# A change to a kernel

A Trainium2 kernel in raw Bass. Each change is traced through the code before it is run; then its result is given, and at the end why.

## The kernel

This version passes the check below. Parts that the changes do not touch are left out, as marked.

~~~python
from contextlib import ExitStack
import numpy as np
import concourse.bass as bass
from concourse import mybir
from concourse.alu_op_type import AluOpType as ALU
ACT = mybir.ActivationFunctionType
AX = mybir.AxisListType.X
F32 = mybir.dt.float32
I32 = mybir.dt.int32
BF16 = mybir.dt.bfloat16
P = 128
D = 128
H = 4
HD = D // H
GT = 4
CT = P // H
EPS = 1e-5
SLOPE = 0.2
BIG = 1e30
def sizes(n_nodes, n_edges):
    node_tiles = -(-(n_nodes + P + 1) // P)
    node_tiles += node_tiles % 2
    unit = P * P
    return node_tiles, -(-n_edges // unit) * P
def build(nc, A, n_nodes, n_edges):
    NT, ET = sizes(n_nodes, n_edges)
    NP = NT * P
    EP = ET * P
    G = ET // GT
    C = ET // CT
    ST = ET // P
    SL = ST * P
    assert G % 4 == 0 and G >= 12 and ET * H == C * P and C % GT == 0 and NP <= 2 * ET * H and 7 * SL <= NP
    def dram(name, shape, dt=F32):
        return nc.dram_tensor(name, shape, dt, kind="Internal").ap()
    qv_table = dram("qv_table", (NP, 2 * D))
    k_table = dram("k_table", (NP, D))
    skip_table = dram("skip_table", (NP, D))
    hs_table = dram("hs_table", (NP, D + H))
    ed_table = dram("ed_table", (NP, 3 * H), BF16)
    gathered = dram("gathered", (G, P, GT * D))
    rows_out = dram("rows_out", (ET * H, P))
    rows_in = dram("rows_in", (ET * H, P))
    with ExitStack() as ctx:
        def sb(name, shape, dt=F32):
            return ctx.enter_context(nc.sbuf_tensor(name, shape, dt))
        phase_sems = []
        def sem(name):
            phase_sems.append(nc.alloc_semaphore(name=name))
            return phase_sems[-1]
        def phase(program, *args):
# ... lines 52 to 54 left out
            phase_sems.clear()
        def sems(name, n):
            return [sem(f"{name}{i}") for i in range(n)]
        X = sb("X", [P, NT, D])
        SUM = sb("SUM", [P, NP])
        W = sb("W", [P, 2 * ET * H])
        W1, W2 = W[:, 0:ET * H], W[:, ET * H:2 * ET * H]
        REL = sb("REL", [P, ET])
        SRC = sb("SRC", [P, ET], I32)
        SCR = sb("SCR", [P, 9472])
        ident = sb("ident", [P, P])
        ident_b = sb("ident_b", [P, P], BF16)
        iota_row = sb("iota_row", [P, P])
        psum = [ctx.enter_context(nc.psum_tensor(f"bank{i}", [P, 512], F32)) for i in range(8)]
        class Carve:
            def __init__(self):
                self.at = 0
            def __call__(self, n):
                self.at += n
                assert self.at <= SCR.shape[1], self.at
                return SCR[:, self.at - n:self.at]
        def chained(eng, s):
            count = [0]
            def link(ins):
                count[0] += 1
                ins.then_inc(s, 1)
                eng.wait_ge(s, count[0])
            return link
        def wait(eng, s, value):
            if not isinstance(value, int) or value > 0:
                eng.wait_ge(s, value)
        def done(eng, s, i, k, each=1, less=0):
            n = len(s)
            wait(eng, s[k % n], (i * (4 // n) + k // n + 1) * each - less)
        def loop(eng, n, body):
            body(0)
            if n > 1:
                with eng.Fori(1, n) as i:
                    body(i)
        def loop_ahead(eng, n, body):
            body(0, False)
            with eng.Fori(1, n - 1) as i:
                body(i, False)
            body(n - 1, True)
        def window_starts(eng, engine, first, i):
            return nc.values_load_multi_w_load_instructions(first[0:1, bass.ds(i * 4 * GT, 4 * GT)], engines=[engine],
                                                            min_val=0, max_val=n_nodes,
                                                            skip_runtime_bounds_check_because="every dst is a node, or the padding's row")[1]
        def cols(t, start, n):
            return t[:, bass.ds(start, n)]
        def setup():
# ... lines 106 to 112 left out
                def _(sp):
                    sp.dma_start(SRC[:, :], A["src_tiles"]).then_inc(s_load, 16)
                    sp.dma_start(dst_i, A["dst_tiles"]).then_inc(s_load, 16)
                    sp.dma_start(first_i, A["tile_first"].partition_broadcast(P)).then_inc(s_load, 16)
                    for c in range(2):
                        ts = slice(c * NT // 2, (c + 1) * NT // 2)
                        sp.dma_start(X[:, ts, :], A["x"].rearrange("(t p) d -> p t d", p=P)[:, ts, :]).then_inc(s_load, 16)
                    sp.wait_ge(s_load, 5 * 16)
                @block.gpsimd
                def _(pool):
                    pool.memset(ident[:, :], 0.0).then_inc(s_const, 1)
                    pool.iota(iota_i, pattern=[[1, P]], base=0, channel_multiplier=0).then_inc(s_iota, 1)
                    pool.wait_ge(s_const, 1)
                    pool.affine_select(out=ident[:, :], in_=ident[:, :], compare_op=ALU.not_equal, fill=1.0,
                                       base=0, pattern=[[-1, P]], channel_multiplier=1).then_inc(s_const, 1)
                @block.vector
                def _(dve):
                    link = chained(dve, s_chain)
                    dve.wait_ge(s_iota, 1)
                    link(nc.vector.tensor_copy(iota_row[:, :], iota_i))
                    dve.wait_ge(s_const, 2)
                    link(nc.vector.tensor_copy(ident_b[:, :], ident[:, :]))
                    dve.wait_ge(s_load, 5 * 16)
                    link(nc.vector.tensor_tensor(REL[:, :], dst_i, first_i, ALU.subtract))
        def moments(link, st, mean, dev, var, s_var):
            link(nc.vector.tensor_tensor(mean, st[:, :, 1], st[:, :, 4], ALU.add))
            link(nc.vector.tensor_scalar(mean, mean, 0.5, None, ALU.mult))
            link(nc.vector.tensor_tensor(dev, st[:, :, 1], st[:, :, 4], ALU.subtract))
            link(nc.vector.tensor_scalar(dev, dev, 0.5, None, ALU.mult))
            link(nc.vector.tensor_tensor(dev, dev, dev, ALU.mult))
            link(nc.vector.tensor_tensor(var, st[:, :, 2], st[:, :, 5], ALU.add))
            link(nc.vector.tensor_scalar(var, var, 1.0 / D, EPS, ALU.mult, ALU.add))
            nc.vector.tensor_tensor(var, var, dev, ALU.add).then_inc(s_var, 1)
        def norm_stats(name, stats, scale_out, shift_out, tmp):
            s_stats, s_chain, s_var, s_std = (sem(f"{name}_{x}") for x in ("stats", "chain", "var", "std"))
            st = stats.rearrange("p (t k) -> p t k", k=6)
            with nc.Block() as block:
                @block.vector
                def _(dve):
                    link = chained(dve, s_chain)
                    def step_dve(i):
                        for k in range(2):
                            t = bass.ds(i * 2 + k, 1)
                            nc.vector.bn_stats(st[:, t, :].rearrange("p a k -> p (a k)"),
                                               X[:, t, :].rearrange("p a d -> p (a d)")).then_inc(s_stats, 1)
                    loop(dve, NT // 2, step_dve)
                    dve.wait_ge(s_stats, NT)
                    mean, dev, var = tmp[:, 0:NT], tmp[:, NT:2 * NT], tmp[:, 2 * NT:3 * NT]
                    moments(link, st, mean, dev, var, s_var)
                    dve.wait_ge(s_std, 1)
                    link(nc.vector.reciprocal(scale_out, var))
                    link(nc.vector.scalar_tensor_tensor(shift_out, mean, -1.0, scale_out, ALU.mult, ALU.mult))
                @block.scalar
                def _(act):
                    act.wait_ge(s_var, 1)
                    var = tmp[:, 2 * NT:3 * NT]
                    nc.scalar.activation(var, var, ACT.Sqrt).then_inc(s_std, 1)
        def node_tables(layer):
            name = f"t{layer}"
            width = 4 * D if layer == 0 else 2 * D
            carve = Carve()
            stats, tmp = carve(6 * NT), carve(3 * NT)
            scale, shift = carve(NT), carve(NT)
            weights, extra = carve(width), carve(width)
            h, hT = ([carve(D) for _ in range(2)] for _ in range(2))
            out = [carve(4 * D if layer == 0 else D + H) for _ in range(2)]
            prod = carve(2 * D)
            norm_stats(f"n{layer}", stats, scale, shift, tmp)
            s_w = sem(f"{name}_weights")
            s_h, s_T, s_hT, s_mm, s_out, s_stored, s_free = (
                sems(f"{name}_{x}", 2) for x in ("h", "T", "hT", "mm", "out", "stored", "free"))
            s_prod = sem(f"{name}_prod")
            if layer == 0:
                loads = [(weights[:, n * D:(n + 1) * D], A[w]) for n, w in enumerate(("Wq", "Wv", "Wk", "Ws"))]
                loads += [(extra[:, n * D:(n + 1) * D], A[b].partition_broadcast(P)) for n, b in enumerate(("bq", "bv", "bk", "bs"))]
                stores = lambda rows, o: [(qv_table[rows, :], o[:, 0:2 * D]), (k_table[rows, :], o[:, 2 * D:3 * D]),
                                          (skip_table[rows, :], o[:, 3 * D:4 * D])]
            else:
                loads = [(weights[:, n * D:(n + 1) * D], A[w]) for n, w in enumerate(("W_src_T", "W_dst_T"))]
                loads += [(extra[:, n * D:(n + 1) * D], A[b].rearrange("h d -> (h d)").partition_broadcast(P)) for n, b in enumerate(("attn_src", "attn_dst"))]
                stores = lambda rows, o: [(hs_table[rows, :], o[:, 0:D + H])]
                e_dst, split = carve(NT * H), carve(NT * H * 3 // 2)
                parts = split.bitcast(BF16).rearrange("p (t q h) -> p t q h", q=3, h=H)
                s_split, s_parts = sem(f"{name}_split"), sem(f"{name}_parts")
            each = 16 * (3 if layer == 0 else 1)
            with nc.Block() as block:
                @block.sync
                def _(sp):
                    for to, of in loads:
                        sp.dma_start(to, of).then_inc(s_w, 16)
                    def step_sp(i):
                        for s in range(2):
                            wait(sp, s_out[s], i + 1)
                            for to, of in stores(bass.ds((i * 2 + s) * P, P), out[s]):
                                sp.dma_start(to, of).then_inc(s_stored[s], 16)
                    loop(sp, NT // 2, step_sp)
                    for s in range(2):
                        sp.wait_ge(s_stored[s], NT // 2 * each)
                    if layer == 1:
                        sp.wait_ge(s_split, 5)
                        sp.dma_start(ed_table.rearrange("(t p) n -> p t n", p=P), parts.rearrange("p t q h -> p t (q h)")).then_inc(s_parts, 16)
                        sp.wait_ge(s_parts, 16)
                @block.scalar
                def _(act):
                    def step_act(i):
                        for s in range(2):
                            t = i * 2 + s
                            wait(act, s_T[s], i)
                            nc.scalar.activation(h[s], X[:, bass.ds(t, 1), :].rearrange("p a d -> p (a d)"),
                                                 ACT.Relu, bias=cols(shift, t, 1), scale=cols(scale, t, 1)).then_inc(s_h[s], 1)
                        for s in range(2):
                            wait(act, s_T[s], i + 1)
                            wait(act, s_mm[s], i)
                            nc.scalar.copy(hT[s], psum[s][:, 0:D]).then_inc(s_hT[s], 1)
                    loop(act, NT // 2, step_act)
                @block.tensor
                def _(pe):
                    pe.wait_ge(s_w, len(loads) * 16)
                    def step_pe(i):
                        for s in range(2):
                            wait(pe, s_h[s], i + 1)
                            wait(pe, s_hT[s], i)
                            nc.tensor.transpose(psum[s][:, 0:D], h[s], ident[:, :]).then_inc(s_T[s], 1)
                        for s in range(2):
                            wait(pe, s_hT[s], i + 1)
                            wait(pe, s_free[s], i)
                            nc.tensor.matmul(psum[2 + s][:, 0:width], hT[s], weights, start=True, stop=True).then_inc(s_mm[s], 1)
                    loop(pe, NT // 2, step_pe)
                @block.vector
                def _(dve):
                    dve.wait_ge(s_w, len(loads) * 16)
                    def step_dve(i):
                        for s in range(2):
                            bank, o = psum[2 + s], out[s]
                            wait(dve, s_mm[s], i + 1)
                            wait(dve, s_stored[s], i * each)
                            if layer == 0:
                                nc.vector.tensor_tensor(o, bank[:, :], extra, ALU.add).then_inc(s_out[s], 1)
                                wait(dve, s_out[s], i + 1)
                                dve.sem_inc(s_free[s], 1)
                            else:
                                at = X[:, bass.ds(i * 2 + s, 1), :].rearrange("p a d -> p (a d)")
                                nc.vector.tensor_copy(o[:, 0:D], bank[:, 0:D])
                                nc.vector.tensor_tensor(at, at, bank[:, D:2 * D], ALU.add)
                                wait(dve, s_out[1 - s], i + s)
                                nc.vector.tensor_tensor(prod, bank[:, 0:2 * D], extra, ALU.mult).then_inc(s_free[s], 1)
                                wait(dve, s_free[s], i + 1)
                                by_head = prod.rearrange("p (a d) -> p a d", d=HD)
                                nc.vector.tensor_reduce(cols(e_dst, (i * 2 + s) * H, H), by_head[:, H:2 * H, :], AX, ALU.add)
                                nc.vector.tensor_reduce(o[:, D:D + H], by_head[:, 0:H, :], AX, ALU.add).then_inc(s_out[s], 1)
                    loop(dve, NT // 2, step_dve)
                    if layer == 1:
                        dve.wait_ge(s_out[1], NT // 2)
                        left = e_dst.rearrange("p (t h) -> p t h", h=H)
                        for q in range(3):
                            nc.vector.tensor_copy(parts[:, :, q, :], left).then_inc(s_split, 1)
                            if q < 2:
                                dve.wait_ge(s_split, 2 * q + 1)
                                nc.vector.tensor_tensor(left, left, parts[:, :, q, :], ALU.subtract).then_inc(s_split, 1)
                                dve.wait_ge(s_split, 2 * q + 2)
        def pass_a(layer):
# ... lines 274 to 276 left out
            win = D if layer == 0 else 3 * H
            hot_dt, eye = (F32, ident) if layer == 0 else (BF16, ident_b)
            table = qv_table if layer == 0 else hs_table
            wtable = k_table if layer == 0 else ed_table
            carve = Carve()
            got = [carve(GT * row) for _ in range(4)]
            def carve_hot(n):
                return carve(n) if layer == 0 else carve(n // 2).bitcast(BF16)
# ... lines 285 to 387 left out
                    def step_pe(i, last):
                        for k in range(4):
                            if not (last and k == 3):
                                transposes(i, k + 1)
                            side(i, k)
# ... lines 393 to 427 left out
                    def step_dve(i, last):
                        for k in range(4):
                            if not (last and k == 3):
                                one_hots(i, k + 1)
                            logits(i, k)
# ... lines 433 to 435 left out
            s_stage, s_T, s_copied = (sem(f"{name}_{x}") for x in ("stage", "T", "copied"))
            with nc.Block() as block:
                @block.scalar
                def _(act):
                    def step_act(i):
                        wait(act, s_T, i)
                        nc.scalar.copy(stage, cols(src, i * GT * P, GT * P)).then_inc(s_stage, 1)
                    loop(act, C // GT, step_act)
                @block.tensor
                def _(pe):
                    def step_pe(i):
                        wait(pe, s_stage, i + 1)
                        wait(pe, s_copied, i)
                        for j in range(GT):
                            last = nc.tensor.transpose(psum[0][:, j * P:(j + 1) * P], stage[:, j * P:(j + 1) * P], ident[:, :])
                        last.then_inc(s_T, 1)
                    loop(pe, C // GT, step_pe)
                @block.vector
                def _(dve):
                    def step_dve(i):
                        wait(dve, s_T, i + 1)
                        nc.vector.tensor_copy(cols(dst, i * GT * P, GT * P), psum[0][:, :]).then_inc(s_copied, 1)
                    loop(dve, C // GT, step_dve)
# ... lines 459 to 549 left out
                def _(act):
                    for h in range(H):
                        act.wait_ge(s_sub, h + 1)
                        nc.scalar.activation(heads[:, h, :], heads[:, h, :], ACT.Exp, scale=scale).then_inc(s_exp, 1)
# ... lines 554 to 565 left out
        def pass_b(layer):
# ... lines 567 to 579 left out
            s_add, s_zero = (sem(f"{name}_{x}") for x in ("add", "zero"))
# ... lines 581 to 585 left out
            with nc.Block() as block:
# ... lines 587 to 612 left out
                    def step_act(i, last):
                        for k in range(4):
                            if not (last and k == 3):
                                distances(i, k + 1)
                            done(act, s_apart, i, k)
                            done(act, s_sum, i, k - 2)
                            nc.scalar.activation(onehot[k % 2], apart[k % 2], ACT.Relu, scale=-1.0, bias=1.0).then_inc(s_hot[k % 2], 1)
                    loop_ahead(act, G // 4, step_act)
                @block.gpsimd
                def _(pool):
                    def step_pool(i):
                        for k in range(4):
                            done(pool, s_kept, i, k, 16)
                            done(pool, s_read, i, k - 2, 1 + layer)
                            nc.gpsimd.tensor_tensor(by_head(msg[k % 2]), by_head(kept[k]), weights_of(W1, i, k), ALU.mult).then_inc(s_msg[k], 1)
                    loop(pool, G // 4, step_pool)
# ... lines 629 to 654 left out
                def _(dve):
# ... lines 656 to 658 left out
                    def halves(t, n):
                        return by_head(t[:, n * GT * D // 2:(n + 1) * GT * D // 2])
# ... lines 661 to 679 left out
                    if layer == 1:
                        for k in range(2):
                            for step, n in between:
                                step(0, k, n)
                    def step_dve(i, last):
                        starts = window_starts(dve, mybir.EngineType.DVE, first, i)
                        for k in range(4):
                            done(dve, s_sum, i, k)
                            for j, (step, n) in enumerate(between):
                                add(i, k, j, starts)
                                if layer == 1 and not (last and k >= 2):
                                    step(i, k + 2, n)
                    loop_ahead(dve, G // 4, step_dve)
        def sums_to_rows(name, onto_x):
            carve = Carve()
            stage = [carve(P) for _ in range(2)]
            s_stage, s_T, s_copied = (sems(f"{name}_{x}", 2) for x in ("stage", "T", "copied"))
            with nc.Block() as block:
                @block.scalar
                def _(act):
                    def step_act(i):
                        for s in range(2):
                            wait(act, s_T[s], i)
                            nc.scalar.copy(stage[s], cols(SUM, (i * 2 + s) * P, P)).then_inc(s_stage[s], 1)
                    loop(act, NT // 2, step_act)
                @block.tensor
                def _(pe):
                    def step_pe(i):
                        for s in range(2):
                            wait(pe, s_stage[s], i + 1)
                            wait(pe, s_copied[s], i)
                            nc.tensor.transpose(psum[s][:, 0:P], stage[s], ident[:, :]).then_inc(s_T[s], 1)
                    loop(pe, NT // 2, step_pe)
                @block.vector
                def _(dve):
                    def step_dve(i):
                        for s in range(2):
                            wait(dve, s_T[s], i + 1)
                            if onto_x:
                                x = X[:, bass.ds(i * 2 + s, 1), :].rearrange("p a d -> p (a d)")
                                nc.vector.tensor_tensor(x, x, psum[s][:, 0:P], ALU.add).then_inc(s_copied[s], 1)
                            else:
                                nc.vector.tensor_copy(cols(SUM, (i * 2 + s) * P, P), psum[s][:, 0:P]).then_inc(s_copied[s], 1)
                    loop(dve, NT // 2, step_dve)
        def gate_and_norm():
            chunk_tiles = max(n for n in range(1, NT + 1) if NT % n == 0 and n * D <= SCR.shape[1] // 2)
            carve = Carve()
            tmp = carve(chunk_tiles * D)
            wg, gamma, beta = carve(3 * D), carve(D), carve(D)
            z, dev, var, mean = carve(NT), carve(NT), carve(NT), carve(NT)
            stats = carve(6 * NT)
            alpha, neg_bg = carve(1), carve(1)
            skip = W[:, 0:NP]
            s_load, s_chain, s_z, s_e, s_stats, s_var, s_std = (sem(f"g_{x}") for x in ("load", "chain", "z", "e", "stats", "var", "std"))
            t3 = lambda t: t.rearrange("p (t d) -> p t d", d=D)
            with nc.Block() as block:
                @block.sync
                def _(sp):
                    sp.dma_start(t3(skip), skip_table.rearrange("(t p) d -> p t d", p=P)).then_inc(s_load, 16)
                    for to, of in ((wg, A["Wg"].rearrange("n a -> (n a)")), (gamma, A["gamma"]), (beta, A["beta"]), (alpha, A["alpha"]), (neg_bg, A["bg"])):
                        sp.dma_start(to, of.partition_broadcast(P)).then_inc(s_load, 16)
                    sp.wait_ge(s_load, 6 * 16)
                @block.scalar
                def _(act):
                    act.wait_ge(s_z, 1)
                    nc.scalar.activation(z, z, ACT.Exp, scale=-1.0).then_inc(s_e, 1)
                    act.wait_ge(s_var, 1)
                    nc.scalar.activation(var, var, ACT.Sqrt).then_inc(s_std, 1)
                @block.vector
                def _(dve):
                    link, v = chained(dve, s_chain), nc.vector
                    over = lambda row, n: row.unsqueeze(1).broadcast_to([P, n, D])
                    spread = lambda col, n: col.unsqueeze(2).broadcast_to([P, n, D])
                    dve.wait_ge(s_load, 6 * 16)
                    for c in range(NT // chunk_tiles):
                        n = chunk_tiles
                        sl, ts = slice(c * n * D, (c + 1) * n * D), slice(c * n, (c + 1) * n)
                        sk, agg = skip[:, sl], SUM[:, sl]
                        link(v.tensor_tensor(t3(tmp), t3(sk), over(wg[:, 0:D], n), ALU.mult))
                        link(v.tensor_reduce(z[:, ts], t3(tmp), AX, ALU.add))
                        link(v.tensor_tensor(t3(tmp), t3(agg), over(wg[:, D:2 * D], n), ALU.mult))
                        link(v.tensor_reduce(var[:, ts], t3(tmp), AX, ALU.add))
                        link(v.tensor_tensor(sk, sk, agg, ALU.subtract))
                        link(v.tensor_tensor(t3(tmp), t3(sk), over(wg[:, 2 * D:3 * D], n), ALU.mult))
                        link(v.tensor_reduce(dev[:, ts], t3(tmp), AX, ALU.add))
                    link(v.tensor_tensor(z, z, var, ALU.add))
                    link(v.scalar_tensor_tensor(z, z, neg_bg, dev, ALU.add, ALU.add))
                    dve.sem_inc(s_z, 1)
                    dve.wait_ge(s_e, 1)
                    link(v.tensor_scalar(z, z, 1.0, None, ALU.add))
                    link(v.reciprocal(z, z))
                    link(v.tensor_tensor(t3(skip), t3(skip), spread(z, NT), ALU.mult))
                    link(v.tensor_tensor(SUM[:, :], SUM[:, :], skip, ALU.add))
                    st = stats.rearrange("p (t k) -> p t k", k=6)
                    for t in range(NT):
                        v.bn_stats(stats[:, 6 * t:6 * t + 6], SUM[:, t * D:(t + 1) * D]).then_inc(s_stats, 1)
                    dve.wait_ge(s_stats, NT)
                    moments(link, st, mean, dev, var, s_var)
                    dve.wait_ge(s_std, 1)
                    link(v.reciprocal(var, var))
                    link(v.tensor_tensor(t3(SUM[:, :]), t3(SUM[:, :]), spread(mean, NT), ALU.subtract))
                    link(v.tensor_tensor(t3(SUM[:, :]), t3(SUM[:, :]), spread(var, NT), ALU.mult))
                    link(v.tensor_tensor(t3(SUM[:, :]), t3(SUM[:, :]), over(gamma, NT), ALU.mult))
                    link(v.tensor_tensor(t3(SUM[:, :]), t3(SUM[:, :]), over(beta, NT), ALU.add))
                    link(v.tensor_scalar(skip, SUM[:, :], 0.0, alpha, ALU.min, ALU.mult))
                    link(v.scalar_tensor_tensor(SUM[:, :], SUM[:, :], 0.0, skip, ALU.max, ALU.add))
                    flat = X[:, :, :].rearrange("p t d -> p (t d)")
                    link(v.tensor_tensor(flat, flat, SUM[:, :], ALU.add))
        def store():
            s_stored = sem("o_stored")
            whole, rest = n_nodes // P, n_nodes % P
            with nc.Block() as block:
                @block.sync
                def _(sp):
                    sp.dma_start(A["out"][0:whole * P, :].rearrange("(t p) d -> p t d", p=P), X[:, 0:whole, :]).then_inc(s_stored, 16)
                    if rest:
                        sp.dma_start(A["out"][whole * P:n_nodes, :], X[0:rest, whole, :]).then_inc(s_stored, 16)
                    sp.wait_ge(s_stored, 16 * (2 if rest else 1))
        phase(setup)
        phase(node_tables, 0)
# ... lines 800 to 811 left out
def kernel(x, src, dst, edge_attr_128, L0_gnn_Wq, L0_gnn_bq, L0_gnn_Wk, L0_gnn_bk, L0_gnn_Wv, L0_gnn_bv,
# ... lines 813 to 817 left out
    NT, ET = sizes(n_nodes, n_edges)
# ... lines 819 to 842 left out
    ins, A = {}, {}
    for name, a in arrays.items():
        a = np.ascontiguousarray(a)
        ins[f"in_{name}"] = a
        A[name] = nc.dram_tensor(f"in_{name}", a.shape, mybir.dt.from_np(a.dtype), kind="ExternalInput").ap()
    A["out"] = nc.dram_tensor("out", (n_nodes, D), F32, kind="ExternalOutput").ap()
# ... lines 849 to 852 left out
~~~

## The check

Each version is built for the chip and then run in the instruction-level simulator with its race detector on. The run must end, and the outputs must be finite and agree with the reference within bounds. A version can fail by a data race, a semaphore race, a deadlock, NaN or inf, wrong values, a read of memory that it has not written, or a refusal by the build. The simulator fills memory that was never written with NaN and refuses most reads of bytes that still belong to an earlier tile. The race detector takes semaphore waits and drains, with what follows from them, as order. Queue order serves between TensorE's matmuls and transposes, except in the row-tile case below; on another engine it does not order a compute instruction's write after an earlier compute instruction's read, whatever the distance. It also counts as data races, when nothing orders them, two engines on one PSUM bank and 32-partition quadrant, reads included; two matmuls from different row tiles of one tiling mode into one bank and quadrant; and two Pool instructions in which different Q7 cores both read or both write the same 16 partitions, the cores being counted from each operand's start partition. A wait on an engine's compute instruction covers its earlier compute instructions. Most reads of SBUF or PSUM bytes last written under another tensor's name are refused, padding included.

## Change 1, to the kernel above

~~~diff
--- before.py
+++ after.py
@@ -13,13 +13,14 @@
 H = 4
 HD = D // H
 GT = 4
+NS = 4
 CT = P // H
 EPS = 1e-5
 SLOPE = 0.2
 BIG = 1e30
 def sizes(n_nodes, n_edges):
     node_tiles = -(-(n_nodes + P + 1) // P)
-    node_tiles += node_tiles % 2
+    node_tiles += -node_tiles % NS
     unit = P * P
     return node_tiles, -(-n_edges // unit) * P
 def build(nc, A, n_nodes, n_edges):
@@ -30,12 +31,11 @@
     C = ET // CT
     ST = ET // P
     SL = ST * P
-    assert G % 4 == 0 and G >= 12 and ET * H == C * P and C % GT == 0 and NP <= 2 * ET * H and 7 * SL <= NP
+    assert G % 4 == 0 and G >= 12 and ET * H == C * P and C % GT == 0 and NP + NT <= 2 * ET * H and 7 * SL <= NP
     def dram(name, shape, dt=F32):
         return nc.dram_tensor(name, shape, dt, kind="Internal").ap()
     qv_table = dram("qv_table", (NP, 2 * D))
-    k_table = dram("k_table", (NP, D))
-    skip_table = dram("skip_table", (NP, D))
+    ks_table = dram("ks_table", (NP, 2 * D))
     hs_table = dram("hs_table", (NP, D + H))
     ed_table = dram("ed_table", (NP, 3 * H), BF16)
     gathered = dram("gathered", (G, P, GT * D))
@@ -60,6 +60,7 @@
         W = sb("W", [P, 2 * ET * H])
         W1, W2 = W[:, 0:ET * H], W[:, ET * H:2 * ET * H]
         REL = sb("REL", [P, ET])
+        z_agg = W[:, NP:NP + NT]
         SRC = sb("SRC", [P, ET], I32)
         SCR = sb("SCR", [P, 9472])
         ident = sb("ident", [P, P])
@@ -93,8 +94,9 @@
                     body(i)
         def loop_ahead(eng, n, body):
             body(0, False)
-            with eng.Fori(1, n - 1) as i:
-                body(i, False)
+            if n > 2:
+                with eng.Fori(1, n - 1) as i:
+                    body(i, False)
             body(n - 1, True)
         def window_starts(eng, engine, first, i):
             return nc.values_load_multi_w_load_instructions(first[0:1, bass.ds(i * 4 * GT, 4 * GT)], engines=[engine],
@@ -174,19 +176,18 @@
             stats, tmp = carve(6 * NT), carve(3 * NT)
             scale, shift = carve(NT), carve(NT)
             weights, extra = carve(width), carve(width)
-            h, hT = ([carve(D) for _ in range(2)] for _ in range(2))
-            out = [carve(4 * D if layer == 0 else D + H) for _ in range(2)]
+            h, hT = ([carve(D) for _ in range(NS)] for _ in range(2))
+            out = [carve(4 * D if layer == 0 else D + H) for _ in range(NS)]
             prod = carve(2 * D)
             norm_stats(f"n{layer}", stats, scale, shift, tmp)
             s_w = sem(f"{name}_weights")
             s_h, s_T, s_hT, s_mm, s_out, s_stored, s_free = (
-                sems(f"{name}_{x}", 2) for x in ("h", "T", "hT", "mm", "out", "stored", "free"))
+                sems(f"{name}_{x}", NS) for x in ("h", "T", "hT", "mm", "out", "stored", "free"))
             s_prod = sem(f"{name}_prod")
             if layer == 0:
                 loads = [(weights[:, n * D:(n + 1) * D], A[w]) for n, w in enumerate(("Wq", "Wv", "Wk", "Ws"))]
                 loads += [(extra[:, n * D:(n + 1) * D], A[b].partition_broadcast(P)) for n, b in enumerate(("bq", "bv", "bk", "bs"))]
-                stores = lambda rows, o: [(qv_table[rows, :], o[:, 0:2 * D]), (k_table[rows, :], o[:, 2 * D:3 * D]),
-                                          (skip_table[rows, :], o[:, 3 * D:4 * D])]
+                stores = lambda rows, o: [(qv_table[rows, :], o[:, 0:2 * D]), (ks_table[rows, :], o[:, 2 * D:4 * D])]
             else:
                 loads = [(weights[:, n * D:(n + 1) * D], A[w]) for n, w in enumerate(("W_src_T", "W_dst_T"))]
                 loads += [(extra[:, n * D:(n + 1) * D], A[b].rearrange("h d -> (h d)").partition_broadcast(P)) for n, b in enumerate(("attn_src", "attn_dst"))]
@@ -194,56 +195,60 @@
                 e_dst, split = carve(NT * H), carve(NT * H * 3 // 2)
                 parts = split.bitcast(BF16).rearrange("p (t q h) -> p t q h", q=3, h=H)
                 s_split, s_parts = sem(f"{name}_split"), sem(f"{name}_parts")
-            each = 16 * (3 if layer == 0 else 1)
+            each = 16 * (2 if layer == 0 else 1)
             with nc.Block() as block:
                 @block.sync
                 def _(sp):
                     for to, of in loads:
                         sp.dma_start(to, of).then_inc(s_w, 16)
                     def step_sp(i):
-                        for s in range(2):
+                        for s in range(NS):
                             wait(sp, s_out[s], i + 1)
-                            for to, of in stores(bass.ds((i * 2 + s) * P, P), out[s]):
+                            for to, of in stores(bass.ds((i * NS + s) * P, P), out[s]):
                                 sp.dma_start(to, of).then_inc(s_stored[s], 16)
-                    loop(sp, NT // 2, step_sp)
-                    for s in range(2):
-                        sp.wait_ge(s_stored[s], NT // 2 * each)
+                    loop(sp, NT // NS, step_sp)
+                    for s in range(NS):
+                        sp.wait_ge(s_stored[s], NT // NS * each)
                     if layer == 1:
                         sp.wait_ge(s_split, 5)
                         sp.dma_start(ed_table.rearrange("(t p) n -> p t n", p=P), parts.rearrange("p t q h -> p t (q h)")).then_inc(s_parts, 16)
                         sp.wait_ge(s_parts, 16)
                 @block.scalar
                 def _(act):
-                    def step_act(i):
-                        for s in range(2):
-                            t = i * 2 + s
-                            wait(act, s_T[s], i)
-                            nc.scalar.activation(h[s], X[:, bass.ds(t, 1), :].rearrange("p a d -> p (a d)"),
-                                                 ACT.Relu, bias=cols(shift, t, 1), scale=cols(scale, t, 1)).then_inc(s_h[s], 1)
-                        for s in range(2):
+                    def normalise(t, s):
+                        nc.scalar.activation(h[s], X[:, bass.ds(t, 1), :].rearrange("p a d -> p (a d)"),
+                                             ACT.Relu, bias=cols(shift, t, 1), scale=cols(scale, t, 1)).then_inc(s_h[s], 1)
+                    for s in range(NS):
+                        normalise(s, s)
+                    def step_act(i, last):
+                        for s in range(NS):
                             wait(act, s_T[s], i + 1)
                             wait(act, s_mm[s], i)
                             nc.scalar.copy(hT[s], psum[s][:, 0:D]).then_inc(s_hT[s], 1)
-                    loop(act, NT // 2, step_act)
+                            if not last:
+                                normalise((i + 1) * NS + s, s)
+                    loop_ahead(act, NT // NS, step_act)
                 @block.tensor
                 def _(pe):
                     pe.wait_ge(s_w, len(loads) * 16)
-                    def step_pe(i):
-                        for s in range(2):
-                            wait(pe, s_h[s], i + 1)
-                            wait(pe, s_hT[s], i)
-                            nc.tensor.transpose(psum[s][:, 0:D], h[s], ident[:, :]).then_inc(s_T[s], 1)
-                        for s in range(2):
+                    for s in range(NS):
+                        pe.wait_ge(s_h[s], 1)
+                        nc.tensor.transpose(psum[s][:, 0:D], h[s], ident[:, :]).then_inc(s_T[s], 1)
+                    def step_pe(i, last):
+                        for s in range(NS):
                             wait(pe, s_hT[s], i + 1)
+                            if not last:
+                                wait(pe, s_h[s], i + 2)
+                                nc.tensor.transpose(psum[s][:, 0:D], h[s], ident[:, :]).then_inc(s_T[s], 1)
                             wait(pe, s_free[s], i)
-                            nc.tensor.matmul(psum[2 + s][:, 0:width], hT[s], weights, start=True, stop=True).then_inc(s_mm[s], 1)
-                    loop(pe, NT // 2, step_pe)
+                            nc.tensor.matmul(psum[NS + s][:, 0:width], hT[s], weights, start=True, stop=True).then_inc(s_mm[s], 1)
+                    loop_ahead(pe, NT // NS, step_pe)
                 @block.vector
                 def _(dve):
                     dve.wait_ge(s_w, len(loads) * 16)
                     def step_dve(i):
-                        for s in range(2):
-                            bank, o = psum[2 + s], out[s]
+                        for s in range(NS):
+                            bank, o = psum[NS + s], out[s]
                             wait(dve, s_mm[s], i + 1)
                             wait(dve, s_stored[s], i * each)
                             if layer == 0:
@@ -251,18 +256,18 @@
                                 wait(dve, s_out[s], i + 1)
                                 dve.sem_inc(s_free[s], 1)
                             else:
-                                at = X[:, bass.ds(i * 2 + s, 1), :].rearrange("p a d -> p (a d)")
+                                at = X[:, bass.ds(i * NS + s, 1), :].rearrange("p a d -> p (a d)")
                                 nc.vector.tensor_copy(o[:, 0:D], bank[:, 0:D])
                                 nc.vector.tensor_tensor(at, at, bank[:, D:2 * D], ALU.add)
-                                wait(dve, s_out[1 - s], i + s)
+                                wait(dve, s_out[s - 1], i + (s > 0))
                                 nc.vector.tensor_tensor(prod, bank[:, 0:2 * D], extra, ALU.mult).then_inc(s_free[s], 1)
                                 wait(dve, s_free[s], i + 1)
                                 by_head = prod.rearrange("p (a d) -> p a d", d=HD)
-                                nc.vector.tensor_reduce(cols(e_dst, (i * 2 + s) * H, H), by_head[:, H:2 * H, :], AX, ALU.add)
+                                nc.vector.tensor_reduce(cols(e_dst, (i * NS + s) * H, H), by_head[:, H:2 * H, :], AX, ALU.add)
                                 nc.vector.tensor_reduce(o[:, D:D + H], by_head[:, 0:H, :], AX, ALU.add).then_inc(s_out[s], 1)
-                    loop(dve, NT // 2, step_dve)
+                    loop(dve, NT // NS, step_dve)
                     if layer == 1:
-                        dve.wait_ge(s_out[1], NT // 2)
+                        dve.wait_ge(s_out[NS - 1], NT // NS)
                         left = e_dst.rearrange("p (t h) -> p t h", h=H)
                         for q in range(3):
                             nc.vector.tensor_copy(parts[:, :, q, :], left).then_inc(s_split, 1)
@@ -277,7 +282,7 @@
             win = D if layer == 0 else 3 * H
             hot_dt, eye = (F32, ident) if layer == 0 else (BF16, ident_b)
             table = qv_table if layer == 0 else hs_table
-            wtable = k_table if layer == 0 else ed_table
+            wtable = ks_table[:, 0:D] if layer == 0 else ed_table
             carve = Carve()
             got = [carve(GT * row) for _ in range(4)]
             def carve_hot(n):
@@ -692,99 +697,164 @@
                     loop_ahead(dve, G // 4, step_dve)
         def sums_to_rows(name, onto_x):
             carve = Carve()
-            stage = [carve(P) for _ in range(2)]
-            s_stage, s_T, s_copied = (sems(f"{name}_{x}", 2) for x in ("stage", "T", "copied"))
+            stage = [carve(P) for _ in range(NS)]
+            wg2, wg3, wg_agg = carve(1), carve(1), carve(1)
+            s_wg, s_diff = sem(f"{name}_wg"), sem(f"{name}_diff")
+            s_stage, s_T, s_copied = (sems(f"{name}_{x}", NS) for x in ("stage", "T", "copied"))
             with nc.Block() as block:
+                if not onto_x:
+                    @block.sync
+                    def _(sp):
+                        for n, to in ((1, wg2), (2, wg3)):
+                            sp.dma_start(to, A["Wg"][n * D:(n + 1) * D, :]).then_inc(s_wg, 16)
+                        sp.wait_ge(s_wg, 2 * 16)
                 @block.scalar
                 def _(act):
                     def step_act(i):
-                        for s in range(2):
+                        for s in range(NS):
                             wait(act, s_T[s], i)
-                            nc.scalar.copy(stage[s], cols(SUM, (i * 2 + s) * P, P)).then_inc(s_stage[s], 1)
-                    loop(act, NT // 2, step_act)
+                            nc.scalar.copy(stage[s], cols(SUM, (i * NS + s) * P, P)).then_inc(s_stage[s], 1)
+                    loop(act, NT // NS, step_act)
                 @block.tensor
                 def _(pe):
+                    if not onto_x:
+                        pe.wait_ge(s_diff, 1)
                     def step_pe(i):
-                        for s in range(2):
+                        for s in range(NS):
                             wait(pe, s_stage[s], i + 1)
                             wait(pe, s_copied[s], i)
+                            if not onto_x:
+                                nc.tensor.matmul(psum[s][:, P:P + 1], stage[s], wg_agg, start=True, stop=True)
                             nc.tensor.transpose(psum[s][:, 0:P], stage[s], ident[:, :]).then_inc(s_T[s], 1)
-                    loop(pe, NT // 2, step_pe)
+                    loop(pe, NT // NS, step_pe)
                 @block.vector
                 def _(dve):
+                    if not onto_x:
+                        dve.wait_ge(s_wg, 2 * 16)
+                        nc.vector.tensor_tensor(wg_agg, wg2, wg3, ALU.subtract).then_inc(s_diff, 1)
                     def step_dve(i):
-                        for s in range(2):
+                        for s in range(NS):
                             wait(dve, s_T[s], i + 1)
                             if onto_x:
-                                x = X[:, bass.ds(i * 2 + s, 1), :].rearrange("p a d -> p (a d)")
+                                x = X[:, bass.ds(i * NS + s, 1), :].rearrange("p a d -> p (a d)")
                                 nc.vector.tensor_tensor(x, x, psum[s][:, 0:P], ALU.add).then_inc(s_copied[s], 1)
                             else:
-                                nc.vector.tensor_copy(cols(SUM, (i * 2 + s) * P, P), psum[s][:, 0:P]).then_inc(s_copied[s], 1)
-                    loop(dve, NT // 2, step_dve)
+                                nc.vector.tensor_copy(cols(z_agg, i * NS + s, 1), psum[s][:, P:P + 1])
+                                nc.vector.tensor_copy(cols(SUM, (i * NS + s) * P, P), psum[s][:, 0:P]).then_inc(s_copied[s], 1)
+                    loop(dve, NT // NS, step_dve)
         def gate_and_norm():
-            chunk_tiles = max(n for n in range(1, NT + 1) if NT % n == 0 and n * D <= SCR.shape[1] // 2)
+            n = max(n for n in range(1, NT) if NT % n == 0 and 2 * n * D <= SCR.shape[1] * 2 // 3)
+            CH = NT // n
+            U = max(u for u in range(1, 6) if n % u == 0)
             carve = Carve()
-            tmp = carve(chunk_tiles * D)
+            tmp = [carve(n * D) for _ in range(2)]
             wg, gamma, beta = carve(3 * D), carve(D), carve(D)
-            z, dev, var, mean = carve(NT), carve(NT), carve(NT), carve(NT)
+            z, dev, var, mean, scale, shift = (carve(NT) for _ in range(6))
             stats = carve(6 * NT)
             alpha, neg_bg = carve(1), carve(1)
             skip = W[:, 0:NP]
-            s_load, s_chain, s_z, s_e, s_stats, s_var, s_std = (sem(f"g_{x}") for x in ("load", "chain", "z", "e", "stats", "var", "std"))
+            s_load, s_chain, s_wg, s_prod, s_dot, s_diff, s_z, s_e, s_var, s_std, s_affine, s_norm, s_scaled, s_rst, s_x = (
+                sem(f"g_{x}") for x in ("load", "chain", "wg", "prod", "dot", "diff", "z", "e", "var", "std",
+                                        "affine", "norm", "scaled", "rst", "x"))
+            s_stats = sem("g_stats")
             t3 = lambda t: t.rearrange("p (t d) -> p t d", d=D)
+            over = lambda row: row.unsqueeze(1).broadcast_to([P, n, D])
+            spread = lambda col: col.unsqueeze(2).broadcast_to([P, n, D])
+            tiles = lambda c: slice(c * n, (c + 1) * n)
+            columns = lambda c: slice(c * n * D, (c + 1) * n * D)
             with nc.Block() as block:
                 @block.sync
                 def _(sp):
-                    sp.dma_start(t3(skip), skip_table.rearrange("(t p) d -> p t d", p=P)).then_inc(s_load, 16)
                     for to, of in ((wg, A["Wg"].rearrange("n a -> (n a)")), (gamma, A["gamma"]), (beta, A["beta"]), (alpha, A["alpha"]), (neg_bg, A["bg"])):
                         sp.dma_start(to, of.partition_broadcast(P)).then_inc(s_load, 16)
+                    sp.dma_start(t3(skip), ks_table[:, D:2 * D].rearrange("(t p) d -> p t d", p=P)).then_inc(s_load, 16)
                     sp.wait_ge(s_load, 6 * 16)
+                @block.gpsimd
+                def _(pool):
+                    pt = nc.gpsimd.tensor_tensor
+                    wg_skip = wg[:, 0:D]
+                    def front(c):
+                        if c >= 2:
+                            pool.wait_ge(s_dot, c - 1)
+                        pt(t3(tmp[c % 2]), t3(skip[:, columns(c)]), over(wg_skip), ALU.mult).then_inc(s_prod, 1)
+                        pool.wait_ge(s_prod, c + 1)
+                        pt(skip[:, columns(c)], skip[:, columns(c)], SUM[:, columns(c)], ALU.subtract).then_inc(s_diff, 1)
+                    def scaled(c):
+                        rows = t3(SUM[:, columns(c)])
+                        pool.wait_ge(s_norm, (c + 1) * n)
+                        pt(rows, rows, over(gamma), ALU.mult).then_inc(s_scaled, 1)
+                    def onto_x(c):
+                        rows = SUM[:, columns(c)]
+                        pool.wait_ge(s_rst, c + 1)
+                        x = X[:, tiles(c), :].rearrange("p t d -> p (t d)")
+                        pt(x, x, rows, ALU.add).then_inc(s_x, 1)
+                    pool.wait_ge(s_wg, 1)
+                    front(0)
+                    front(1)
+                    for c in range(CH):
+                        scaled(c)
+                        if c + 2 < CH:
+                            front(c + 2)
+                        onto_x(c)
                 @block.scalar
                 def _(act):
-                    act.wait_ge(s_z, 1)
-                    nc.scalar.activation(z, z, ACT.Exp, scale=-1.0).then_inc(s_e, 1)
-                    act.wait_ge(s_var, 1)
-                    nc.scalar.activation(var, var, ACT.Sqrt).then_inc(s_std, 1)
+                    def gate(c):
+                        act.wait_ge(s_z, c + 1)
+                        nc.scalar.activation(z[:, tiles(c)], z[:, tiles(c)], ACT.Exp, scale=-1.0).then_inc(s_e, 1)
+                    gate(0)
+                    for c in range(CH):
+                        if c + 1 < CH:
+                            gate(c + 1)
+                        act.wait_ge(s_var, c + 1)
+                        nc.scalar.activation(var[:, tiles(c)], var[:, tiles(c)], ACT.Sqrt).then_inc(s_std, 1)
+                        act.wait_ge(s_affine, c + 1)
+                        with act.Fori(c * n // U, (c + 1) * n // U) as i:
+                            for j in range(U):
+                                t = i * U + j
+                                rows = cols(SUM, t * D, D)
+                                nc.scalar.activation(rows, rows, ACT.Identity, bias=cols(shift, t, 1), scale=cols(scale, t, 1)).then_inc(s_norm, 1)
                 @block.vector
                 def _(dve):
                     link, v = chained(dve, s_chain), nc.vector
-                    over = lambda row, n: row.unsqueeze(1).broadcast_to([P, n, D])
-                    spread = lambda col, n: col.unsqueeze(2).broadcast_to([P, n, D])
                     dve.wait_ge(s_load, 6 * 16)
-                    for c in range(NT // chunk_tiles):
-                        n = chunk_tiles
-                        sl, ts = slice(c * n * D, (c + 1) * n * D), slice(c * n, (c + 1) * n)
-                        sk, agg = skip[:, sl], SUM[:, sl]
-                        link(v.tensor_tensor(t3(tmp), t3(sk), over(wg[:, 0:D], n), ALU.mult))
-                        link(v.tensor_reduce(z[:, ts], t3(tmp), AX, ALU.add))
-                        link(v.tensor_tensor(t3(tmp), t3(agg), over(wg[:, D:2 * D], n), ALU.mult))
-                        link(v.tensor_reduce(var[:, ts], t3(tmp), AX, ALU.add))
-                        link(v.tensor_tensor(sk, sk, agg, ALU.subtract))
-                        link(v.tensor_tensor(t3(tmp), t3(sk), over(wg[:, 2 * D:3 * D], n), ALU.mult))
-                        link(v.tensor_reduce(dev[:, ts], t3(tmp), AX, ALU.add))
-                    link(v.tensor_tensor(z, z, var, ALU.add))
-                    link(v.scalar_tensor_tensor(z, z, neg_bg, dev, ALU.add, ALU.add))
-                    dve.sem_inc(s_z, 1)
-                    dve.wait_ge(s_e, 1)
-                    link(v.tensor_scalar(z, z, 1.0, None, ALU.add))
-                    link(v.reciprocal(z, z))
-                    link(v.tensor_tensor(t3(skip), t3(skip), spread(z, NT), ALU.mult))
-                    link(v.tensor_tensor(SUM[:, :], SUM[:, :], skip, ALU.add))
-                    st = stats.rearrange("p (t k) -> p t k", k=6)
-                    for t in range(NT):
-                        v.bn_stats(stats[:, 6 * t:6 * t + 6], SUM[:, t * D:(t + 1) * D]).then_inc(s_stats, 1)
-                    dve.wait_ge(s_stats, NT)
-                    moments(link, st, mean, dev, var, s_var)
-                    dve.wait_ge(s_std, 1)
-                    link(v.reciprocal(var, var))
-                    link(v.tensor_tensor(t3(SUM[:, :]), t3(SUM[:, :]), spread(mean, NT), ALU.subtract))
-                    link(v.tensor_tensor(t3(SUM[:, :]), t3(SUM[:, :]), spread(var, NT), ALU.mult))
-                    link(v.tensor_tensor(t3(SUM[:, :]), t3(SUM[:, :]), over(gamma, NT), ALU.mult))
-                    link(v.tensor_tensor(t3(SUM[:, :]), t3(SUM[:, :]), over(beta, NT), ALU.add))
-                    link(v.tensor_scalar(skip, SUM[:, :], 0.0, alpha, ALU.min, ALU.mult))
-                    link(v.scalar_tensor_tensor(SUM[:, :], SUM[:, :], 0.0, skip, ALU.max, ALU.add))
-                    flat = X[:, :, :].rearrange("p t d -> p (t d)")
-                    link(v.tensor_tensor(flat, flat, SUM[:, :], ALU.add))
+                    v.tensor_tensor(wg[:, 0:D], wg[:, 0:D], wg[:, 2 * D:3 * D], ALU.add).then_inc(s_wg, 1)
+                    def dots(c):
+                        ts = tiles(c)
+                        dve.wait_ge(s_prod, c + 1)
+                        v.tensor_reduce(z[:, ts], t3(tmp[c % 2]), AX, ALU.add).then_inc(s_dot, 1)
+                        dve.wait_ge(s_dot, c + 1)
+                        v.scalar_tensor_tensor(z[:, ts], z[:, ts], neg_bg, z_agg[:, ts], ALU.add, ALU.add).then_inc(s_z, 1)
+                    def front(c):
+                        ts, rows, diff = tiles(c), SUM[:, columns(c)], skip[:, columns(c)]
+                        dve.wait_ge(s_e, c + 1)
+                        link(v.tensor_scalar(z[:, ts], z[:, ts], 1.0, None, ALU.add))
+                        link(v.reciprocal(z[:, ts], z[:, ts]))
+                        dve.wait_ge(s_diff, c + 1)
+                        link(v.tensor_tensor(t3(diff), t3(diff), spread(z[:, ts]), ALU.mult))
+                        link(v.tensor_tensor(rows, rows, diff, ALU.add))
+                        with dve.Fori(c * n // U, (c + 1) * n // U) as i:
+                            for j in range(U):
+                                v.bn_stats(cols(stats, (i * U + j) * 6, 6), cols(SUM, (i * U + j) * D, D)).then_inc(s_stats, 1)
+                        dve.wait_ge(s_stats, (c + 1) * n)
+                        st = stats.rearrange("p (t k) -> p t k", k=6)[:, ts, :]
+                        moments(link, st, mean[:, ts], dev[:, ts], var[:, ts], s_var)
+                        dve.wait_ge(s_std, c + 1)
+                        link(v.reciprocal(scale[:, ts], var[:, ts]))
+                        v.scalar_tensor_tensor(shift[:, ts], mean[:, ts], -1.0, scale[:, ts], ALU.mult, ALU.mult).then_inc(s_affine, 1)
+                    def back(c):
+                        rows, low = SUM[:, columns(c)], skip[:, columns(c)]
+                        dve.wait_ge(s_scaled, c + 1)
+                        link(v.tensor_tensor(t3(rows), t3(rows), over(beta), ALU.add))
+                        link(v.tensor_scalar(low, rows, 0.0, alpha, ALU.min, ALU.mult))
+                        v.scalar_tensor_tensor(rows, rows, 0.0, low, ALU.max, ALU.add).then_inc(s_rst, 1)
+                    dots(0)
+                    for c in range(CH + 1):
+                        if c < CH:
+                            front(c)
+                        if c + 1 < CH:
+                            dots(c + 1)
+                        if c:
+                            back(c - 1)
         def store():
             s_stored = sem("o_stored")
             whole, rest = n_nodes // P, n_nodes % P
~~~

### Trace

1. Hunks in order.
- `NS = 4`; `sizes` rounds NT up to a multiple of 4; the assert becomes `NP + NT <= 2 * ET * H`; `ks_table` replaces `k_table` and `skip_table`.
- `z_agg = W[:, NP:NP + NT]`; `loop_ahead` skips its middle loop when n is 2 or less.
- `node_tables`: four slots of `h`, `hT`, `out`; PSUM banks 0..3 for transposes and 4..7 for matmuls; seven semaphore families of 4; ScalarE and TensorE run one step ahead.
- `pass_a`: `wtable` becomes a column slice of `ks_table`.
- `sums_to_rows`: four slots, a one-column matmul against `wg_agg`, and a copy into `z_agg`.
- `gate_and_norm`: split into CH chunks over Pool, ScalarE and VectorE, with about fifteen semaphores.

2. Do the `node_tables` slots fit? Layer 0 carves 11·NT + 1024 + 1024 + 2048 + 256 floats, which is 4352 + 11·NT. Layer 1 carves 21·NT + 512 + 1024 + 528 + 256, which is 2320 + 21·NT. At NT = 80, as an example, these are 5232 and 4000 of 9472. Real sizes are not printed. The widest matmul output is 512 fp32, exactly one bank, and NS + s ends at bank 7.

3. Can the look-ahead in `node_tables` lock or race? ScalarE first issues `normalise(s, s)` for s = 0..3, so each `s_h` is 1. TensorE transposes each, so each `s_T` is 1.
- Trip 0, s = 0: ScalarE waits `s_T` >= 1, copies bank 0 to `hT[0]`, then normalises tile 4 into `h[0]`. The transpose that read `h[0]` is covered by the `s_T` wait.
- TensorE waits `s_hT` >= 1 and `s_h` >= 2, transposes into bank 0 (its copy has finished), then waits `s_free` >= 0 and runs the matmul.
- Middle trip i: ScalarE wants `s_T` >= i+1, issued by TensorE in trip i-1, and `s_mm` >= i, also from trip i-1. Neither needs anything later from ScalarE.
- The last trip issues no normalise and no transpose, and the counts match. The handshake makes progress.

4. VectorE in layer 1: is `prod` safe? `wait(dve, s_out[s - 1], i + (s > 0))` gives `s_out[3]` >= i at s = 0, the previous trip's last slot, and `s_out[s-1]` >= i+1 otherwise. Each time the preceding reductions out of `prod` have completed. The final wait on `s_out[NS - 1]` for NT // NS covers the last tile.

5. Stores: `each` is 32 in layer 0, with two stores per slot. Columns 2D:4D of `out` hold Wk then Ws, so `ks_table[:, 0:D]` is k and `[:, D:2D]` is skip. The use of `wtable` inside `pass_a` is left out.

6. `sums_to_rows`: who writes `wg_agg` before the matmul? SP loads `wg2` and `wg3` (`s_wg` 32), VectorE subtracts with `s_diff`, and TensorE waits on `s_diff`. Slot s writes bank s, column 128, then columns 0:128. A later start in the same bank clears written bits but not data, as the Trainium skill's PSUM page states, so column 128 survives the transpose. `s_T` on the transpose covers the matmul before it. VectorE copies both, and `s_copied` on the second covers the first. `z_agg` lies past NP in `W`, so the skip load into `W[:, 0:NP]` does not touch it. Algebra: skip·(w1+w3) + agg·(w2−w3) equals the old sum.

7. `gate_and_norm`, Pool data. `front(c)` writes `tmp[c % 2]` after `s_dot` >= c-1, so chunk c-2 has been reduced. It subtracts SUM from skip only after its own product (`s_prod` >= c+1). VectorE changes SUM of chunk c only after `s_diff` >= c+1. Loaded data reaches Pool through VectorE's load wait and then `s_wg`. The memory order closes.

8. `gate_and_norm`, progress. The selection `range(1, NT)` forces n < NT, so CH >= 2. The three queues at the start:
- ScalarE: `gate(0)`, then at c = 0 `if c + 1 < CH: gate(c + 1)`, that is `act.wait_ge(s_z, 2)`, and only after it `act.wait_ge(s_var, 1)`, Sqrt, `s_std` + 1.
- VectorE: `dots(0)`, then at c = 0 `front(0)`, then `dots(1)`.
- Pool: `front(0)`, `front(1)`, then `scaled(0)`, which waits for `s_norm` >= n.

By hand: Pool raises `s_prod` and `s_diff` to 2 and then waits for `s_norm`. VectorE in `dots(0)` brings `s_dot` to 1 and `s_z` to 1. ScalarE runs the Exp for chunk 0, so `s_e` is 1, and then sits in `gate(1)` waiting for `s_z` >= 2.

VectorE enters `front(0)`: `s_e` >= 1 passes, `s_diff` >= 1 passes, bn_stats gives `s_stats` = n, and `moments` raises `s_var` to 1. Then comes `dve.wait_ge(s_std, 1)`.

9. Question: can anything raise `s_z` to 2 or `s_std` to 1 here? `s_z` is incremented only by the `scalar_tensor_tensor` in `dots`. The call `dots(1)` stands after `front(0)` in the loop: `if c < CH: front(c)` and then `if c + 1 < CH: dots(c + 1)`. `s_std` is incremented only by ScalarE's Sqrt, which stands behind `gate(1)` in ScalarE's program. So VectorE waits for ScalarE's Sqrt, and ScalarE waits for VectorE's `dots(1)`. Both waits belong to in-order instruction streams, so neither is passed over. Pool waits for `s_norm`, which also comes from ScalarE behind the same point. Nothing else increments either semaphore: a cycle.

10. Does CH or timing break the cycle? With CH = 1 the `gate(1)` call would vanish, but n < NT excludes that. No data or rate enters; the same waits block on every schedule.

11. Remaining place: `back(c)` reuses skip columns for `low` after the linked add that read them, and `onto_x(c)` waits on `s_rst`. These would be sound if they were reached.

12. Weighing. Slot counts, banks, look-ahead and memory order in the earlier phases hold on the printed lines. The size assert depends on unprinted sizes and gives no ground for a refusal. The certain fault is the ScalarE and VectorE cycle at the first chunk of `gate_and_norm`, between `s_z` >= 2 and `s_std` >= 1. The run is expected to stop there with engines waiting for ever.

Verdict before the run: it deadlocks (chance of passing: 2 in 100).

### Result

The version deadlocked.

~~~text
DeadlockException: Deadlock detected!
simulate(): machine quiescent with 26 timeline(s) still parked — deadlock:
  core 0 I-3170: parked on SemWait { wait: SyncWait { sync_type: semaphore, id: 111, ant_name: Some("g_norm"), wait_mode: sem_ge_imm, wait_value: Some(20), wait_reg: None }, receive_overhead_ns: 35 }
  core 0 I-3206: parked on SemWait { wait: SyncWait { sync_type: semaphore, id: 106, ant_name: Some("g_z"), wait_mode: sem_ge_imm, wait_value: Some(2), wait_reg: None }, receive_overhead_ns: 8 }
[cut]
~~~

## Trying a fix

Step 9 found this cycle. The message's I-3206, on g_z for 2, is ScalarE in `gate(1)`; I-3170, on g_norm for 20, is Pool in `scaled(0)`, so n is 20. VectorE's `s_std` wait lies in the cut part. Moving `gate(c + 1)` behind chunk c's normalisation breaks it.

~~~diff
--- before.py
+++ after.py
@@ -804,6 +804,4 @@
                     gate(0)
                     for c in range(CH):
-                        if c + 1 < CH:
-                            gate(c + 1)
                         act.wait_ge(s_var, c + 1)
                         nc.scalar.activation(var[:, tiles(c)], var[:, tiles(c)], ACT.Sqrt).then_inc(s_std, 1)
@@ -814,4 +812,6 @@
                                 rows = cols(SUM, t * D, D)
                                 nc.scalar.activation(rows, rows, ACT.Identity, bias=cols(shift, t, 1), scale=cols(scale, t, 1)).then_inc(s_norm, 1)
+                        if c + 1 < CH:
+                            gate(c + 1)
                 @block.vector
                 def _(dve):
~~~

Sqrt and normalisation of chunk c now need only `front(c)`, and `gate(c + 1)` then needs `dots(c + 1)`, which follows `front(c)`. Pool's `front(c + 1)` needs only normalisation through chunk c - 1 and `back(c - 2)`, both already issued. Counts, tiles and space stay the same. The second Exp raises `s_e` after VectorE's first wait on it. The remaining risk is a fault in code this run never reached, such as the Pool accesses or the later values. Chance of passing: 88 in 100.

The patched version passed the check.

The pass bears out the cause: the only lines that differ take ScalarE's wait on `s_z` for chunk c + 1 out from before chunk c's Sqrt. The patch gives up ScalarE's look-ahead over the gate, since the Exp of chunk c + 1 now follows chunk c's normalisation; the split into chunks stays. The forecast's "needs only normalisation through chunk c - 1 and `back(c - 2)`" leaves out `pool.wait_ge(s_dot, c - 1)`: `front(c + 1)` also needs `dots(c - 1)` once c is at least 1, which VectorE has issued by then. The pass settles nothing about the chip.

## Why change 1 failed

The deciding rule comes from the code: each engine's program runs in order, and neither `s_z` nor `s_std` has another source. Before the change, VectorE raised `s_z` once for the whole array, ahead of its wait on `s_std`, so no such cycle could form. A chip would hang too: the Trainium skill's hang guide lists unsatisfiable semaphore waits among causes of hangs (not run).

The trace in hindsight. The trace's verdict was right. Steps 8 and 9 decided it: they set the order of `gate(1)` and the Sqrt against that of `front(0)` and `dots(1)`, and listed the sources of both semaphores. Step 5 left the use of `wtable` in `pass_a` to lines not printed, and step 12 left the size assert open. The run settles the assert, because the simulation started. The patched version keeps the four-slot pipeline, the `wg_agg` matmul and the chunk buffers of steps 3 to 7 and 11, so those closings hold under the check.

To carry over. When a whole-array phase is split into chunks with one engine looking a chunk ahead, write each engine's waits and increments for the first chunk in program order, and check that the look-ahead wait does not stand before an increment that its own producer needs first.
